# A change to a kernel

A Trainium2 kernel in raw Bass. Each change is traced through the code before it is run; then its result is given, and at the end why.

## The inputs

From the reference program:

~~~python
kernel_name = 'mk_xattn_ffn_d4_seqx_r8_81a8c9'
~~~

The reference program's inputs, by name, type and shape:

~~~text
x: float32 [8, 128, 512]
ctx_4096: float32 [8, 128, 512]
itok_BxS2_0_2047: int32 [8, 128]
mask_1x1xSxS2_ff0: float32 [1, 1, 128, 128]
L0_xattn_Wq: float32 [512, 512]
L0_xattn_Wk: float32 [512, 128]
L0_xattn_Wv: float32 [512, 128]
L0_xattn_Wo: float32 [512, 512]
L0_ffn_gate_t: int32 [1792, 512]
L0_ffn_up_t: int32 [1792, 512]
L0_ffn_down_t: int32 [512, 1792]
L0_ffn_gate_s: float32 [1792]
L0_ffn_up_s: float32 [1792]
L0_ffn_down_s: float32 [512]
L1_xattn_Wq: float32 [512, 4096]
L1_xattn_Wk: float32 [512, 1024]
L1_xattn_Wv: float32 [512, 1024]
L1_xattn_Wo: float32 [4096, 512]
L1_xattn_q_norm_w: float32 [128]
L1_xattn_k_norm_w: float32 [128]
L1_ffn_router_w: float32 [8, 512]
L1_ffn_router_b: float32 [8]
L1_ffn_A: float32 [8, 16, 512]
L1_ffn_Bm: float32 [8, 512, 16]
L2_xattn_Wq: float32 [512, 512]
L2_xattn_Wk: float32 [512, 128]
L2_xattn_Wv: float32 [512, 128]
L2_xattn_Wo: float32 [512, 512]
L2_ffn_W_gate: float32 [512, 8]
L2_ffn_b_gate: float32 [8]
L2_ffn_W_e: float32 [8, 512, 512]
L2_ffn_b_e: float32 [8, 512]
L3_xattn_q_proj_w: float32 [4096, 512]
L3_xattn_k_proj_w: float32 [1024, 512]
L3_xattn_v_proj_w: float32 [1024, 512]
L3_xattn_o_proj_w: float32 [512, 4096]
L3_xattn_q_norm_w: float32 [128]
L3_xattn_k_norm_w: float32 [128]
L3_ffn_base_w: float32 [512, 512]
L3_ffn_base_b: float32 [512]
L3_ffn_A: float32 [64, 512]
L3_ffn_B: float32 [16, 512, 64]
L3_ffn_router_w: float32 [16, 512]
~~~

## The kernel

This version passes the check below. Parts that the changes do not touch are left out, as marked.

~~~python
from contextlib import ExitStack
import numpy as np
import concourse.bass as bass
from concourse import mybir
F32 = mybir.dt.float32
F16 = mybir.dt.float16
BF16 = mybir.dt.bfloat16
I32 = mybir.dt.int32
U32 = mybir.dt.uint32
ALU = mybir.AluOpType
ACT = mybir.ActivationFunctionType
AXX = mybir.AxisListType.X
P = 128
B = 8
S = 128
# ... lines 16 to 19 left out
HPG = 4
# ... lines 21 to 24 left out
UNITS = B * G
FIRST = 6
CHAINS = UNITS + 4
ROUTED2 = 19
WSCALE = 64.0
UNSCALE = 1.0 / WSCALE
# ... lines 31 to 133 left out
TILES, LATE = (2, 1), (0, 1)
# ... lines 135 to 156 left out
def build(nc, ins, out):
    ctx = ExitStack()
    with ctx:
        def sb(name, shape, dt):
            return ctx.enter_context(nc.sbuf_tensor(name, [P] + shape, dt))
        def sem(name):
            return ctx.enter_context(nc.semaphore(name))
        x = sb("x", [B, D], F32)
        xn = sb("xn", [2, D], F32)
        xnT_hi, xnT_lo = sb("xnT_hi", [DC, T], F16), sb("xnT_lo", [DC, T], F16)
        ctxT_hi, ctxT_lo = sb("ctxT_hi", [DC, T], F16), sb("ctxT_lo", [DC, T], F16)
# ... lines 168 to 170 left out
        wgate2_hi, wgate2_lo = sb("wgate2_hi", [DC * 8], F16), sb("wgate2_lo", [DC * 8], F16)
        pos = sb("pos", [B], I32)
        raw = sb("raw", [2, QKV], F32)
        wa_hi, wa_lo = sb("wa_hi", [2, QKV], F16), sb("wa_lo", [2, QKV], F16)
        wo_hi, wo_lo = sb("wo_hi", [2, WOUT], F16), sb("wo_lo", [2, WOUT], F16)
        stats = sb("stats", [B, 6], F32)
        mv = sb("mv", [B, 2], F32)
# ... lines 178 to 192 stand in the diff
        sq_hi, sq_lo = qT_hi[:, 0, :], qT_lo[:, 0, :]
        ones16 = sb("ones16", [1], F16)
        sumsq = sb("sumsq", [2], F32)
        rms_log, rms_r0, rms_t, rms_a = (sb(n, [6], F32) for n in ("rms_log", "rms_r0", "rms_t", "rms_a"))
        rms_r = sb("rms_r", [8, 6], F32)
# ... lines 198 to 201 left out
        masked = sb("masked", [HPG * S], F32)
        bd_hi, bd_lo = sb("bd_hi", [2, 4 * HPG * S], F16), sb("bd_lo", [2, 4 * HPG * S], F16)
        qh_hi, qh_lo = bd_hi, bd_lo
# ... lines 205 to 216 left out
        ident_16, ident_b = sb("ident_16", [P], F16), sb("ident_b", [P], BF16)
# ... lines 218 to 224 left out
        q_parts = hid_flat[:, :].bitcast(F16)
        p16 = hid_flat[:, :].bitcast(F16)
        def p_part(part, h, tiles):
            at = part * tiles * HPG * S
            return p16[:, at:at + tiles * HPG * S].rearrange("p (j h t) -> p j h t", j=tiles, h=HPG)[:, :, h, :]
        def p_turned_slot(s, tiles):
            return 0 if tiles == 2 else s % 2 * 2 * HPG * S
        def p_turned_part(s, part, j, tiles):
            at = p_turned_slot(s, tiles) + (part * tiles + j) * HPG * S
            return pT_flat[:, at:at + HPG * S]
        k_parts = squares[:, 0:256].bitcast(F16)
# ... lines 236 to 270 left out
        def kv_bank(u):
            return bank[(KV, PT0)[u % 2]]
        def quad(q):
            return bank[q][:, :].rearrange("p (b c) -> p b c", b=4)
        bank = [ctx.enter_context(nc.psum_tensor(f"bank{i}", [P, 512], F32)) for i in range(8)]
# ... lines 276 to 287 left out
        def halves16(q):
            return bank[q][:, :].bitcast(F16)
# ... lines 290 to 292 left out
        ident = c("ident")
# ... lines 294 to 301 left out
        x_loaded = [sem(f"x_loaded{i}") for i in range(4)]
        const_loaded, expert_b_loaded, pos_loaded, wgate2_loaded = (
            sem(n) for n in ("const_loaded", "expert_b_loaded", "pos_loaded", "wgate2_loaded"))
        ctx_loaded = [sem(f"ctx_loaded{i}") for i in range(2)]
        raw_loaded = [sem(f"raw_loaded{i}") for i in range(2)]
        hi_split, split_done = sem("hi_split"), sem("split_done")
        ctx_hi_split, ctx_split, wgate2_split = sem("ctx_hi_split"), sem("ctx_split"), sem("wgate2_split")
        qkv_used, out_used = sem("qkv_used"), sem("out_used")
        w_comb_ready = sem("w_comb_ready")
# ... lines 311 to 320 stand in the diff
            sem("w_" + n) for n in ("masked", "rowmax", "max", "inv", "meank", "meanq", "newton", "vlo", "plo",
                                    "qlo", "klo", "olo", "y"))
        (nb_projq, nb_proj, nb_turn_a, nb_turn_b, nb_turn_k, nb_maxT, nb_oT, nb_out) = (
            sem("nb_" + n) for n in ("projq", "proj", "turn_a", "turn_b", "turn_k", "maxT", "oT", "outp"))
        (ng_scores, ng_turned, ng_attn) = (sem("ng_" + n) for n in ("scores", "turned", "attn"))
        (nb_vhi, nb_qhi, nb_khi, nb_qst_a, nb_kst, nb_ohi, ng_exp) = (
            sem(n) for n in ("nb_vhi", "nb_qhi", "nb_khi", "nb_qst_a", "nb_kst", "nb_ohi", "ng_exp"))
        (nb_vlo, nb_rope_q, nb_rope_k, nb_qlo, nb_klo, nb_qst_b, nb_max_hi, nb_max_lo, nb_max_rows, nb_inv, nb_on, nb_olo,
         nb_y, ng_max) = (
            sem(n) for n in ("nb_vlo", "nb_rope_q", "nb_rope_k", "nb_qlo", "nb_klo", "nb_qst_b", "nb_max_hi", "nb_max_lo",
                             "nb_max_rows", "nb_inv", "nb_on", "nb_olo", "nb_y", "ng_max"))
        n_consts, nb_qn, nb_kn, nb_qparts, nb_kparts, ng_plo = (
            sem(n) for n in ("n_consts", "nb_qn", "nb_kn", "nb_qparts", "nb_kparts", "ng_plo"))
        angles, sines = sem("angles"), sem("sines")
        f0_gu, f0_y, f0_silu, f0_hid, f0_split, down_scaled, f0_add = (
            sem("f0_" + n) for n in ("gu", "y", "silu", "hid", "split", "down_scaled", "add"))
        f0_split_hi = sem("f0_split_hi")
        rt_z, rt_copy, rt_step, rt_exp, rt_done = (sem("rt_" + n) for n in ("z", "copy", "step", "exp", "done"))
        mx_mixed, mx_T, mx_hi, mx_lo, mx_y, mx_add, base_b_added = (
            sem("mx_" + n) for n in ("mixed", "T", "hi", "lo", "y", "add", "base_b_added"))
        e_y, e_tmp, e_relu, e_add = (sem("e_" + n) for n in ("y", "tmp", "relu", "add"))
        stored = sem("stored")
        block = ctx.enter_context(nc.Block())
        @block.sync
        def _(sp):
            sp.dma_start(pos[:, :], ins["pos"]).then_inc(pos_loaded, 16)
            for q in range(4):
                sp.dma_start(x[:, 2 * q:2 * q + 2, :], ins["x"][:, 2 * q:2 * q + 2, :]).then_inc(x_loaded[q], 16)
            sp.dma_start(raw[:, 0, :], ins["w_qkv0"][0]).then_inc(raw_loaded[0], 16)
            sp.dma_start(const[:, :], ins["const"]).then_inc(const_loaded, 16)
            def load(k, name, i):
# ... lines 352 to 354 left out
                sp.dma_start(dst, ins[name][i]).then_inc(raw_loaded[k % 2], 16)
            for h in range(2):
                sp.dma_start(ctx_raw[h], ins["ctxT"][h]).then_inc(ctx_loaded[h], 16)
            def load_item(k):
                name, i = ITEMS[k][0:2]
                if k >= 2:
                    sp.wait_ge(split_done, k - 1)
                load(k, name, i)
            def turn_probs(n, s):
                U = n * UNITS + s
                runs = HPG * TILES[n]
                if U:
                    sp.wait_ge(w_attn, U if n == 0 else max(U - 1, UNITS))
                at = p_turned_slot(s, TILES[n])
                sp.wait_ge(w_phi, U + 1)
                sp.dma_start_transpose(pT_flat[:, at:at + runs * S].rearrange("p (r t) -> p r t", r=runs),
                                       p16[:, 0:runs * S]).then_inc(w_turned_hi, 16)
                at += runs * S
                sp.wait_ge(w_plo, U + 1)
                sp.dma_start_transpose(pT_flat[:, at:at + runs * S].rearrange("p (r t) -> p r t", r=runs),
                                       p16[:, runs * S:2 * runs * S]).then_inc(w_turned, 16)
            for k in range(1, FIRST_LOAD[0]):
                load_item(k)
# ... lines 378 to 385 stand in the diff
                if n == 0:
                    for k in range(FIRST_LOAD[0] + len(WIDE_LOADS[0]), FIRST_LOAD[1]):
                        load_item(k)
            sp.wait_ge(mx_add, 2 * B)
            sp.dma_start(out, x[:, :, :]).then_inc(stored, 16)
            sp.wait_ge(stored, 16)
        @block.gpsimd
        def _(pool):
# ... lines 394 to 407 left out
            def roped_k(b):
# ... lines 409 to 411 left out
                pool.tensor_tensor(kn[:, 0:P], ropek_a[:, :], ropek_b[:, :], ALU.add).then_inc(nb_kn, 1)
            def q_lo(b):
                pool.wait_ge(nb_qhi, b + 1)
                pool.tensor_tensor(q_part_slots[:, 1], qn[:, :].rearrange("p (m c d) -> p m c d", m=2, d=ND),
                                   q_part_slots[:, 0], ALU.subtract).then_inc(nb_qparts, 1)
            def k_lo(b):
                pool.wait_ge(nb_khi, b + 1)
                pool.tensor_tensor(k_part_slots[:, 2], kn[:, 0:P].rearrange("p (m c d) -> p m c d", m=2, d=ND),
                                   k_part_slots[:, 0], ALU.subtract).then_inc(nb_kparts, 1)
            def max_lo(n, b):
                BB = n * B + b
                pool.wait_ge(nb_max_hi, BB + 1)
                pool.tensor_tensor(max_slots[:, 1], negmax_n[:, :].rearrange("p (m h) -> p m h", m=2), max_slots[:, 0],
                                   ALU.subtract).then_inc(nb_max_lo, 1)
            def probs_lo(n, j):
# ... lines 427 to 431 left out
                pool.tensor_tensor(lo, p32, hi, ALU.subtract).then_inc(ng_plo, 1)
# ... lines 433 to 454 left out
            pool.tensor_copy(ident_16[:, :], ident)
            pool.tensor_copy(ident_b[:, :], ident)
            pool.tensor_copy(chunk_rows[:, :, :], c("max_chunk").unsqueeze(2).broadcast_to([P, G, P]))
            pool.memset(max_parts[:, :], 0.0)
            for h in range(2):
                pool.wait_ge(ctx_hi_split, h + 1)
                pool.tensor_tensor(ctxT_lo[:, :, h * 512:(h + 1) * 512], ctx_raw[h].rearrange("p (c t) -> p c t", c=DC),
                                   ctxT_hi[:, :, h * 512:(h + 1) * 512], ALU.subtract).then_inc(ctx_split, 1)
# ... lines 463 to 469 left out
            pool.tensor_tensor(wgate2_lo[:, :], wgate2[:, :], wgate2_hi[:, :], ALU.subtract).then_inc(wgate2_split, 1)
# ... lines 471 to 477 left out
        def _(pe):
# ... lines 479 to 486 left out
            def tok(b):
                return slice(b * S, (b + 1) * S)
            def normed(n, early=None):
                for b in range(B):
# ... lines 491 to 495 left out
                    for k in range(DC):
                        mm = pe.transpose(bank[4 + b % 4][:, k * P:(k + 1) * P], xn_slot[b % 4][:, k * P:(k + 1) * P], ident)
# ... lines 498 to 513 left out
            def narrow(n, name, filler):
# ... lines 515 to 539 left out
                def turn_q(b, half):
# ... lines 541 to 557 left out
                    mm.then_inc((nb_turn_a, nb_turn_b)[half], 1)
                def turn_k(b):
                    pe.wait_ge(nb_qst_a, n * B + b + 1)
                    for ch in range(4):
                        mm = pe.transpose(halves16(Q)[:, ch * P:(ch + 1) * P],
                                          k_parts[:, ch * P:(ch + 1) * P], ident_16[:, :])
                    mm.then_inc(nb_turn_k, 1)
                def scores(b, e):
# ... lines 566 to 652 left out
                for j in range(-G, UNITS + 4):
# ... lines 654 to 657 left out
                    if 3 <= g <= 5 and f < B:
                        scores(f, first[g])
                    if 2 <= j <= UNITS + 1:
                        attend(j - 2)
                    if 3 <= g <= 5 and f < B:
                        scores(f, first[g] + 1)
# ... lines 664 to 667 left out
                    if g == 2 and f < B:
                        turn_q(f, 1)
                        turn_k(f)
# ... lines 671 to 674 left out
                    if g in (4, 5) and f < B:
                        scores(f, first[g] + 2)
# ... lines 677 to 765 left out
                down_proj(last, 7)
                pe.wait_ge(f0_gu, 4 * FP)
                pe.sem_inc(qkv_used, 1)
            def wide(n, ln, name, tiles):
# ... lines 770 to 776 stand in the diff
                    for h in range(HPG):
# ... lines 778 to 787 stand in the diff
                        sh, sl_ = (ctxT_hi, ctxT_lo) if j == 0 else (xnT_hi, xnT_lo)
                        mm = passes(kv_bank(s)[:, j * 256:(j + 1) * 256],
# ... lines 790 to 795 stand in the diff
                        pe.wait_ge(w_olo, U - 1)
                    v = (s - 1) % 4
                    mm = passes(bank[O][:, :], [(v_hi[:, v, j * P:(j + 1) * P], v_lo[:, v, j * P:(j + 1) * P],
                                                 p_turned_part(s - 1, 0, j, tiles), p_turned_part(s - 1, 1, j, tiles))
                                                for j in range(tiles)])
                    mm.then_inc(w_attn, 1)
                def project_q(U, s, parts=(0, 1)):
                    p = s + 5
                    half, h, sl = p // 4 % 2, p % 4, (par_a + p // B) % 2
# ... lines 805 to 817 left out
                    where = slice(half * 512, (half + 1) * 512)
                    w = [slice(k * 512 + h * P, k * 512 + (h + 1) * P) for k in range(DC)]
                    mm = passes(q_bank(p)[:, :], [(wa_hi[:, sl, w[k]], wa_lo[:, sl, w[k]], xnT_hi[:, k, where],
                                                 xnT_lo[:, k, where]) for k in range(DC) if k // 2 in parts],
# ... lines 822 to 832 stand in the diff
                        pe.wait_ge(w_meanq, U + 5)
                    for b in range(4):
                        for part, sq in enumerate((sq_hi, sq_lo)):
                            mm = pe.matmul(sum_bank(s + 5)[:, 256 + b:257 + b], sq[:, b * P:(b + 1) * P], ones16[:, :],
                                           start=part == 0, stop=part == 1)
                    mm.then_inc(w_sums, 1)
                def out_proj(U, s, half):
                    early = 2 if tiles == 2 else 2
                    r = (s - 1) % 16
                    sl = (par_o + r // B) % 2
                    if half == 0:
                        if r % B == 0:
                            weights("w_out" + name, (s - 1) // B)
# ... lines 846 to 850 left out
                    mm = passes(y_bank(n, s - 1)[:, :], [(oT_hi[:, h * S:(h + 1) * S], oT_lo[:, h * S:(h + 1) * S],
                                                 wh[:, h, :], wl[:, h, :]) for h in (range(0, early), range(early, HPG))[half]],
                                start=half == 0, stop=half == 1)
                    if half == 1:
                        mm.then_inc(w_out, 1)
                def step(s):
                    U = n * UNITS + s
                    if s < UNITS:
                        scores(U, s)
                    if s < UNITS - 2:
                        project_kv(U, s)
                    if s < UNITS - 4 and tiles == 1:
                        sum_q(U - 1, s - 1)
                    if s >= 1 and not LATE[n]:
                        attend(U, s)
                    if s < UNITS - 2 and (s + 2) % B == B - 1:
                        pe.wait_ge(w_kvproj, U + 3)
# ... lines 868 to 875 stand in the diff
                        out_proj(U - LATE[n], s - LATE[n], 0)
                        out_proj(U - LATE[n], s - LATE[n], 1)
                        if (s - LATE[n] - 1) % B == B - 1:
                            pe.wait_ge(w_out, U - LATE[n])
# ... lines 880 to 899 left out
                project_kv(U - 2, -2)
                sum_q(U - 4, -4)
                project_q(U - 2, -2)
# ... lines 903 to 909 stand in the diff
                    step(s)
            def router(n, ln, wh, wl, cols):
                def logits_of(b):
# ... lines 913 to 923 left out
            def turn_mixed(n, b, chunks):
# ... lines 925 to 927 left out
                for k in range(chunks):
                    at = bank[b % 2 if n == 0 else k // 4]
                    mm = pe.transpose(at[:, k % 4 * P:(k % 4 + 1) * P], mixed[:, b % 2, k * P:(k + 1) * P], ident)
# ... lines 931 to 1055 left out
        def _(act):
            def high(k, p):
# ... lines 1058 to 1065 left out
                src, scale = landed(k, p)
                act.activation(split_to(k, p)[0], src, ACT.Copy, scale=scale).then_inc(hi_split, 1)
            def inverse_roots(n, g):
# ... lines 1069 to 1072 left out
                act.activation(ln_r0[:, lo:hi], ln_log[:, lo:hi], ACT.Exp, scale=-0.5).then_inc(ln_act, 1)
            def tile_high(n, b):
                act.wait_ge(ln_T, n * B + b + 1)
                act.activation(xnT_hi[:, :, b * S:(b + 1) * S],
                               ln_bank(n, b)[:, :].rearrange("p (c t) -> p c t", c=DC), ACT.Copy).then_inc(ln_hi, 1)
            def flow_norm(n, g):
                lo, hi = LN_GROUPS[n][g]
                act.wait_ge(ln_shift, flow_link(n, g) + 1)
                for b in range(lo, hi):
                    if b >= 4:
                        act.wait_ge(ln_T, n * B + b - 3)
                    act.activation(flow_slot[b % 4], x[:, b, :], ACT.Identity, bias=ln_b[:, b:b + 1],
                                   scale=ln_r[:, b:b + 1]).then_inc(ln_norm, 1)
# ... lines 1086 to 1091 left out
            def ctx_high(h):
                act.wait_ge(ctx_loaded[h], 16)
                act.activation(ctxT_hi[:, :, h * 512:(h + 1) * 512], ctx_raw[h].rearrange("p (c t) -> p c t", c=DC),
                               ACT.Copy).then_inc(ctx_hi_split, 1)
            def narrow(n, rope):
                def q_part(b):
# ... lines 1098 to 1100 left out
                    if rope:
                        act.wait_ge(nb_qn, b + 1)
                        src, scale = qn[:, :], 1.0
                    else:
                        act.wait_ge(nb_projq, BB + 1)
                        src, scale = bank[Q][:, :], 0.25 * UNSCALE
                    for slot in (0, 2):
                        op = act.activation(q_part_slots[:, slot], src.rearrange("p (m c d) -> p m c d", m=2, d=ND), ACT.Copy,
                                            scale=scale)
                    op.then_inc(nb_qhi, 1)
                def k_part(b):
# ... lines 1112 to 1114 left out
                    if rope:
                        act.wait_ge(nb_kn, b + 1)
                        src, scale = kn[:, 0:P], 1.0
                    else:
                        src, scale = bank[KV][:, 0:P], UNSCALE
                    for slot in (0, 1):
                        op = act.activation(k_part_slots[:, slot], src.rearrange("p (m c d) -> p m c d", m=2, d=ND), ACT.Copy,
                                            scale=scale)
                    op.then_inc(nb_khi, 1)
                def v_part(b):
# ... lines 1125 to 1130 left out
                    act.activation(vn_hi[:, b % 4, :, 0:ND], bank[KV][:, P:2 * P].rearrange("p (g d) -> p g d", d=ND), ACT.Copy,
                                   scale=UNSCALE).then_inc(nb_vhi, 1)
                def q_rows(b):
# ... lines 1134 to 1137 left out
                    act.activation(qst[:, b % 2, 0:1024], halves16(Q)[:, :], ACT.Copy).then_inc(nb_qst_a, 1)
                def max_hi(b):
# ... lines 1140 to 1144 left out
                    act.activation(max_slots[:, 0], src, ACT.Copy).then_inc(nb_max_hi, 1)
# ... lines 1146 to 1154 left out
                def out_hi(b):
# ... lines 1156 to 1158 left out
                    act.activation(oT_hi[:, :], o_bank(2 * b + 1)[:, :], ACT.Copy).then_inc(nb_ohi, 1)
# ... lines 1160 to 1198 left out
            def gate(v):
# ... lines 1200 to 1204 left out
                act.activation(silu[:, v % 2, :], bank[2 * (v % 2)][:, :], ACT.Silu,
                               scale=c("gate_s")[:, cc:cc + 1]).then_inc(f0_silu, 1)
# ... lines 1207 to 1216 left out
            def wide(n, tiles):
                width = tiles * S
                nr = 4 + tiles
                def queries(p):
                    act.wait_ge(w_qproj, n * UNITS + p + 1)
                    if p:
                        act.wait_ge(w_sums, n * UNITS + p)
                    act.activation(squares[:, 0:512], q_bank(p)[:, :], ACT.Square, scale=UNSCALE)
                    act.activation(sq_hi, q_bank(p)[:, :], ACT.Square, scale=UNSCALE).then_inc(w_sqq, 1)
                    act.activation(qh_hi[:, p // 4 % 2, p % 4 * 512:(p % 4 + 1) * 512], q_bank(p)[:, :], ACT.Copy,
                                   scale=w_comb[:, n:n + 1]).then_inc(w_qhi, 1)
                def root(chain, lo, hi):
                    act.activation(rms_log[:, lo:hi], rms_a[:, lo:hi], ACT.Ln).then_inc(w_log, 1)
                    act.wait_ge(w_log, n * CHAINS + chain)
                    act.activation(rms_r0[:, lo:hi], rms_log[:, lo:hi], ACT.Exp, scale=-0.5).then_inc(w_rms0, 1)
# ... lines 1232 to 1237 stand in the diff
                                       ACT.Square, accum_out=sumsq[:, j:j + 1])
                    kv = kv_bank(u)[:, 0:tiles * 256].rearrange("p (j s) -> p j s", j=tiles)
                    act.activation(v_hi[:, u % 4, 0:width].rearrange("p (j s) -> p j s", j=tiles), kv[:, :, P:2 * P],
                                   ACT.Copy, scale=UNSCALE).then_inc(w_vhi, 1)
                def prologue():
# ... lines 1243 to 1255 left out
                    act.wait_ge(w_kvproj, U + 1)
                    if n:
                        act.wait_ge(w_meank, U)
                    keys_of(0)
# ... lines 1260 to 1274 stand in the diff
                    U = n * UNITS + s
                    chain = n * CHAINS + s + 7
                    par, ring = s % 2, (s // 4 * 4 - 4) % 8
                    has_k, has_q = s < UNITS - 2, s + 4 < UNITS
                    def soft():
                        if s < UNITS:
# ... lines 1281 to 1283 left out
                            for h in range(HPG):
                                bk, at = divmod(h * width, 512)
                                if tiles == 2:
                                    src, scale = bank[S0 + bk][:, at:at + width], rms_r[:, ring + h, s % 4:s % 4 + 1]
                                else:
                                    src, scale = masked[:, h * S:(h + 1) * S], 1.0
                                op = act.activation(probs[:, par, h * width:(h + 1) * width], src, ACT.Exp,
                                                    bias=negmax[:, par, h:h + 1], scale=scale, accum_out=total[:, par, h:h + 1])
                            op.then_inc(w_exp, 1)
                    def keys():
                        if has_k:
                            act.wait_ge(w_kvproj, U + 3)
                            act.wait_ge(w_meank, U + 2)
                            if s >= 2:
                                act.wait_ge(w_attn, U - 1)
                            keys_of(s + 2)
                    def roots():
                        if has_k or has_q:
                            if has_k:
# ... lines 1303 to 1305 left out
                            lo, hi = 0 if has_q else 4, nr if has_k else 4
                            act.activation(rms_log[:, lo:hi], rms_a[:, lo:hi], ACT.Ln).then_inc(w_log, 1)
                            act.wait_ge(w_log, chain)
                            act.activation(rms_r0[:, lo:hi], rms_log[:, lo:hi], ACT.Exp, scale=-0.5).then_inc(w_rms0, 1)
                    def out_hi():
                        if 1 <= s - LATE[n] <= UNITS:
                            act.wait_ge(w_attn, U - LATE[n])
                            if s - LATE[n] >= 2:
                                act.wait_ge(w_out, U - LATE[n] - 1)
                            act.activation(oT_hi[:, :], bank[O][:, :], ACT.Copy).then_inc(w_ohi, 1)
                    def probs_hi():
                        if s < UNITS:
                            act.wait_ge(w_inv, U + 1)
                            if U:
                                act.wait_ge(w_turned_hi, 16 * U)
                            for h in range(HPG):
# ... lines 1322 to 1336 stand in the diff
                        roots()
                    else:
                        out_hi()
                        keys()
                        soft()
# ... lines 1342 to 1351 stand in the diff
                for s in range(UNITS + 1 + LATE[n]):
                    step(s)
            def router(n, E, low, soft):
                if n == 2:
                    for q in range(2):
                        act.wait_ge(rt_done, B + q + 2)
                        act.activation(down[:, 4 * q:4 * q + 4, 0:low], quad(q)[:, :, E:E + low], ACT.Copy,
                                       scale=0.5 * UNSCALE).then_inc(rt_copy, 1)
                elif low:
                    for b in range(B):
                        act.wait_ge(rt_done, n * B + b + 1)
                        act.activation(down[:, b, 0:low], bank[b][:, E:E + low], ACT.Copy, scale=0.5 * UNSCALE).then_inc(rt_copy, 1)
# ... lines 1364 to 1366 left out
            def mix(n, chunks):
                for b in range(B):
# ... lines 1369 to 1371 left out
                    for k in range(0, chunks, 4):
                        w = min(4, chunks - k) * P
                        src = bank[b % 2 if n == 0 else k // 4]
                        op = act.activation(mixT(n, b)[0][:, k * P:k * P + w], src[:, 0:w], ACT.Copy)
# ... lines 1376 to 1378 left out
            def ffn2():
                def relu(r):
# ... lines 1381 to 1386 left out
                    act.activation(hid[:, r % 2, :], ytmp[:, r % 2, :], ACT.Relu, scale=route[:, b, e:e + 1]).then_inc(e_relu, 1)
# ... lines 1388 to 1427 left out
        def _(dve):
            def low(k, p):
                dve.wait_ge(hi_split, PIECES * k + p + 1)
                src, scale = landed(k, p)
                hi, lo = split_to(k, p)
                op = dve.scalar_tensor_tensor(lo, src, scale, hi, ALU.mult, ALU.subtract)
                if p == PIECES - 1:
                    op.then_inc(split_done, 1)
            def scale_down(j):
# ... lines 1437 to 1439 left out
                dve.scalar_tensor_tensor(src, src.bitcast(I32), WSCALE, c("down_s").unsqueeze(1).broadcast_to([P, 2, D]),
# ... lines 1441 to 1469 left out
            def norm_tile(n, b):
                if b >= 4:
                    dve.wait_ge(ln_T, n * B + b - 3)
                if n in (3, 7) and b == 2:
                    dve.wait_ge(w_turned_hi, 16 * (n // 4 + 1) * UNITS)
                    dve.wait_ge(w_turned, 16 * (n // 4 + 1) * UNITS)
# ... lines 1476 to 1482 left out
            def low_part(n, b):
                dve.wait_ge(ln_hi, n * B + b + 1)
                dve.tensor_tensor(xnT_lo[:, :, b * S:(b + 1) * S], ln_bank(n, b)[:, :].rearrange("p (c t) -> p c t", c=DC),
                                  xnT_hi[:, :, b * S:(b + 1) * S], ALU.subtract).then_inc(ln_lo, 1)
# ... lines 1487 to 1530 left out
            def narrow(n, rope):
# ... lines 1532 to 1554 left out
                def kv_part(b):
# ... lines 1556 to 1565 left out
                    dve.scalar_tensor_tensor(vn_lo[:, b % 4, :, 0:ND], heads(bank[KV][:, P:2 * P], G), UNSCALE,
                                             vn_hi[:, b % 4, :, 0:ND], ALU.mult, ALU.subtract).then_inc(nb_vlo, 1)
# ... lines 1568 to 1590 left out
                def k_rows(b):
# ... lines 1592 to 1597 left out
                    for m in range(2):
                        half = slice(m * 64, (m + 1) * 64)
                        op = dve.tensor_copy(kst[half, b % 2, :, m, :], halves16(Q)[half, 0:512].rearrange("p (c t) -> p c t", c=4))
                    op.then_inc(nb_kst, 1)
                def spread_max(b):
# ... lines 1603 to 1606 left out
                    dve.tensor_tensor(max_rows[:, b % 2, :].rearrange("p (h t) -> p h t", h=HPG),
                                      bank[S0][:, :].bitcast(BF16)[:, 0:P].unsqueeze(1).broadcast_to([P, HPG, P]),
                                      c("max_head").unsqueeze(2).broadcast_to([P, HPG, P]), ALU.mult).then_inc(nb_max_rows, 1)
                def normalise(b, half):
                    BB = n * B + b
                    t = 2 * BB + half
                    dve.wait_ge(ng_attn, BB * G + 4 * half + 4)
                    o = o_bank(2 * b + half)[:, 0:16 * (ND + 1)].rearrange("p (h d) -> p h d", h=16)
                    dve.reciprocal(inv_total_n[:, half, :], o[:, :, ND]).then_inc(nb_inv, 1)
# ... lines 1616 to 1618 left out
                    dve.tensor_tensor(heads(on[:, half * 256:(half + 1) * 256], 16), o[:, :, 0:ND],
                                      inv_total_n[:, half, :].unsqueeze(2).broadcast_to([P, 16, ND]), ALU.mult).then_inc(nb_on, 1)
                def out_lo(b):
                    dve.wait_ge(nb_ohi, n * B + b + 1)
                    dve.tensor_tensor(oT_lo[:, :], o_bank(2 * b + 1)[:, :], oT_hi[:, :], ALU.subtract).then_inc(nb_olo, 1)
# ... lines 1624 to 1689 left out
            def hidden(v):
# ... lines 1691 to 1705 left out
                dve.tensor_tensor(hid_lo[:, j % 2, ch, where], hid[:, v % 2, :], hid_hi[:, j % 2, ch, where],
                                  ALU.subtract).then_inc(f0_split, 1)
# ... lines 1708 to 1751 left out
            def wide(n, tiles, eps):
                width = tiles * S
                nr = 4 + tiles
                def refine(s, chain, lo, hi):
                    dve.wait_ge(w_rms0, chain)
                    newton(rms_a[:, lo:hi], rms_r0[:, lo:hi], rms_t[:, lo:hi], rms_r[:, s % 8, lo:hi], w_newton,
                           (chain - 1) * 3)
# ... lines 1759 to 1766 stand in the diff
                                             v_hi[:, v, 0:width].rearrange("p (j s) -> p j s", j=tiles),
                                             ALU.mult, ALU.subtract).then_inc(w_vlo, 1)
                def queries(p):
                    dve.wait_ge(w_sqq, n * UNITS + p + 1)
                    dve.tensor_tensor(sq_lo, squares[:, 0:512], sq_hi, ALU.subtract).then_inc(w_sqlo, 1)
                    dve.wait_ge(w_qhi, n * UNITS + p + 1)
                    piece = slice(p % 4 * 512, (p % 4 + 1) * 512)
# ... lines 1774 to 1782 stand in the diff
                                      ALU.mult, ALU.add).then_inc(w_meanq, 1)
                def mean_keys(s):
                    dve.wait_ge(w_vhi, n * UNITS + s + 3)
                    dve.tensor_scalar(rms_a[:, 4:nr], sumsq[:, 0:tiles], 1.0 / P, eps * WSCALE * WSCALE, ALU.mult,
                                      ALU.add).then_inc(w_meank, 1)
                def prologue():
                    first = n * CHAINS
# ... lines 1790 to 1795 left out
                    for b in range(4 if n == 0 else 6, B):
                        low_part(4 * n + 2, b)
                    mean_q(1)
                    queries(2)
                    refine(-3, first + 2, 0, 4)
                    mean_keys(-2)
                    refine(-2, first + 3, 4, nr)
# ... lines 1803 to 1816 stand in the diff
                def step(s):
                    U = n * UNITS + s
                    chain = n * CHAINS + s + 7
                    par, ring = s % 2, (s // 4 * 4 - 4) % 8
                    has_k, has_q = s < UNITS - 2, s + 4 < UNITS
                    def maxima():
                        if s < UNITS:
                            root = rms_r[:, ring:ring + 4, s % 4]
                            dve.wait_ge(w_scores, U + 1)
                            if s >= 1:
                                dve.wait_ge(w_exp, U)
                            if tiles == 2:
# ... lines 1829 to 1835 left out
                            else:
                                for h in range(HPG):
                                    op = dve.scalar_tensor_tensor(masked[:, h * S:(h + 1) * S], bank[S0][:, h * S:(h + 1) * S],
                                                                  rms_r[:, ring + h, s % 4:s % 4 + 1], c("mask"), ALU.mult, ALU.add)
# ... lines 1840 to 1844 left out
                    def add():
                        if 2 <= s - LATE[n] <= UNITS + 1:
                            dve.wait_ge(w_out, U - LATE[n] - 1)
# ... lines 1848 to 1854 left out
                    def mean_k():
                        if has_k:
                            mean_keys(s)
                    def out_lo():
                        if 1 <= s - LATE[n] <= UNITS:
                            dve.wait_ge(w_ohi, U - LATE[n])
                            dve.tensor_tensor(oT_lo[:, :], bank[O][:, :], oT_hi[:, :], ALU.subtract).then_inc(w_olo, 1)
                    def probs_lo():
                        if s < UNITS:
                            dve.wait_ge(w_phi, U + 1)
                            if U:
                                dve.wait_ge(w_turned, 16 * U)
                            for h in range(HPG):
                                pr = probs[:, par, h * width:(h + 1) * width].rearrange("p (j t) -> p j t", j=tiles)
                                op = dve.scalar_tensor_tensor(p_part(1, h, tiles), pr, inv_total[:, par, h:h + 1],
                                                              p_part(0, h, tiles), ALU.mult, ALU.subtract)
                            op.then_inc(w_plo, 1)
# ... lines 1872 to 1879 stand in the diff
                            mean_q(s + 4)
                        if has_k:
                            mean_k()
                    def roots():
                        if has_k or has_q:
                            refine(s, chain, 0 if has_q else 4, nr if has_k else 4)
                        if has_k:
                            keys(s)
                    def weights_low(s):
                        for k, p in wide_pieces(n, s):
                            low(k, p)
                    maxima()
                    if tiles == 2:
                        add()
# ... lines 1894 to 1904 stand in the diff
                        means()
                        weights_low(s - 1)
# ... lines 1907 to 1913 stand in the diff
                    step(s)
                    t = s - LATE[n]
                    if t >= UNITS - B + 2:
# ... lines 1917 to 1927 left out
            def router(n, E, bias, low, soft, eps):
# ... lines 1929 to 1934 left out
                elif n == 1:
                    dve.wait_ge(rt_z, B + 1)
                    for q in range(2):
                        op = dve.scalar_tensor_tensor(logits[:, 4 * q:4 * q + 4, 0:E], quad(PT0)[:, :, 8 * q:8 * q + 8], UNSCALE,
                                                      bias.unsqueeze(1).broadcast_to([P, 4, E]), ALU.mult, ALU.add)
# ... lines 1940 to 1948 left out
                if soft:
                    route_link(dve.tensor_reduce(rmax[:, :], lg, AXX, ALU.max))
                    route_link(dve.tensor_tensor(rprob[:, :, 0:E], lg, rmax[:, :].unsqueeze(2).broadcast_to([P, B, E]),
                                                 ALU.subtract))
# ... lines 1953 to 1955 left out
                    route_link(dve.tensor_tensor(rprob[:, :, 0:E], expl[:, :, 0:E],
                                                 rinv[:, :].unsqueeze(2).broadcast_to([P, B, E]), ALU.mult))
# ... lines 1958 to 1965 left out
                if soft:
# ... lines 1967 to 1970 left out
                    route_link(dve.tensor_tensor(gates[:, :, :], top[:, :, 0:2],
                                                 ginv[:, :].unsqueeze(2).broadcast_to([P, B, 2]), ALU.mult))
# ... lines 1973 to 1981 left out
            def mix(n, E, R, scale):
                chunks = E * R // P
                def blend(b):
# ... lines 1985 to 1991 left out
                    w = route[:, b, 0:E].unsqueeze(2).broadcast_to([P, E, R])
                    h = (down[:, b, :].rearrange("p (e r) -> p e r", e=E) if E * R == P
                         else down[:, b, 0:R].unsqueeze(1).broadcast_to([P, E, R]))
                    dve.tensor_tensor(m, h, w, ALU.mult).then_inc(mx_mixed, 1)
                def mixed_low(b):
                    dve.wait_ge(mx_hi, n * B + b + 1)
                    hi, lo = mixT(n, b)
                    for k in range(0, chunks, 4):
                        w = min(4, chunks - k) * P
                        src = bank[b % 2 if n == 0 else k // 4]
                        op = dve.tensor_tensor(lo[:, k * P:k * P + w], src[:, 0:w], hi[:, k * P:k * P + w], ALU.subtract)
                    op.then_inc(mx_lo, 1)
                def add(b):
# ... lines 2005 to 2008 left out
                    dve.scalar_tensor_tensor(x[:, b, :], y, scale, x[:, b, :], ALU.mult, ALU.add).then_inc(mx_add, 1)
# ... lines 2010 to 2173 left out
~~~

## The check

Each version is built for the chip and then run in the instruction-level simulator with its race detector on. The run must end, and the outputs must be finite and agree with the reference within bounds. A version can fail by a data race, a semaphore race, a deadlock, NaN or inf, wrong values, a read of memory that it has not written, or a refusal by the build. The simulator fills memory that was never written with NaN and refuses most reads of bytes that still belong to an earlier tile.

## Change 1, to the kernel above

~~~diff
--- before.py
+++ after.py
@@ -178,15 +178,15 @@
         ln_log, ln_r0, ln_t, ln_r = (sb(n, [B], F32) for n in ("ln_log", "ln_r0", "ln_t", "ln_r"))
         ln_a, ln_b = sb("ln_a", [B], F32), sb("ln_b", [B], F32)
         qn = sb("qn", [D], F32)
-        kn_pair = sb("kn", [2, 2 * P], F32)
-        kn = kn_pair[:, 0]
+        kn = sb("kn", [P], F32)
+        k16 = sb("k16", [4 * P], F16)
         probs = sb("probs", [2, HPG * 2 * S], F32)
         pT = sb("pT", [2, 2, HPG * S], F16)
         pT_hi, pT_lo = pT[:, 0], pT[:, 1]
         pT_flat = pT[:, :, :, :].rearrange("p a j r -> p (a j r)")
         v_hi, v_lo = sb("v_hi", [4, 2 * P], F16), sb("v_lo", [4, 2 * P], F16)
         qT_hi, qT_lo = sb("qT_hi", [2, HPG * S], F16), sb("qT_lo", [2, HPG * S], F16)
-        kT_hi, kT_lo = sb("kT_hi", [4 * S], F16), sb("kT_lo", [4 * S], F16)
+        kT = sb("kT", [4 * S], F16)
         oT_hi, oT_lo = sb("oT_hi", [HPG * S], F16), sb("oT_lo", [HPG * S], F16)
         negmax = sb("negmax", [2, HPG], F32)
         squares = sb("squares", [6 * P], F32)
@@ -311,10 +311,10 @@
         ln_stats = sem("ln_stats")
         ln_aggr, ln_est, ln_act, ln_newton, ln_shift, ln_norm, ln_T, ln_hi, ln_lo = (
             sem(n) for n in ("ln_aggr", "ln_est", "ln_act", "ln_newton", "ln_shift", "ln_norm", "ln_T", "ln_hi", "ln_lo"))
-        (w_kvproj, w_qproj, w_kT, w_sums, w_scores, w_attn, w_out) = (
-            sem("w_" + n) for n in ("kvproj", "qproj", "kT", "sums", "scores", "attn", "outp"))
+        (w_kvproj, w_qproj, w_sums, w_scores, w_attn, w_out) = (
+            sem("w_" + n) for n in ("kvproj", "qproj", "sums", "scores", "attn", "outp"))
         w_sqlo = sem("w_sqlo")
-        w_turned_hi, w_turned = sem("w_turned_hi"), sem("w_turned")
+        w_turned_hi, w_turned, w_kturned = sem("w_turned_hi"), sem("w_turned"), sem("w_kturned")
         (w_exp, w_sqq, w_log, w_rms0, w_vhi, w_phi, w_qhi, w_khi, w_ohi) = (
             sem("w_" + n) for n in ("exp", "sqq", "log", "rms0", "vhi", "phi", "qhi", "khi", "ohi"))
         (w_masked, w_rowmax, w_max, w_inv, w_meank, w_meanq, w_newton, w_vlo, w_plo, w_qlo, w_klo, w_olo, w_y) = (
@@ -378,8 +378,20 @@
                 if k == 2:
                     sp.dma_start(expert_b[:, :, :], ins["expert_b"]).then_inc(expert_b_loaded, 16)
                     sp.dma_start(wgate2[:, :], ins["wgate2"]).then_inc(wgate2_loaded, 16)
+            def turn_keys(n, u):
+                U = n * UNITS + u
+                runs = 2 * TILES[n]
+                sp.wait_ge(w_khi, U + 1)
+                sp.wait_ge(w_klo, U + 1)
+                if U:
+                    sp.wait_ge(w_scores, U)
+                sp.dma_start_transpose(kT[:, 0:runs * S].rearrange("p (r t) -> p r t", r=runs),
+                                       k16[:, 0:runs * P]).then_inc(w_kturned, 16)
             for n in range(2):
+                turn_keys(n, 0)
                 for s in range(UNITS):
+                    if s < UNITS - 1:
+                        turn_keys(n, s + 1)
                     turn_probs(n, s)
                     for k in wide_loads(n, s):
                         load_item(k)
@@ -770,7 +782,7 @@
                 par_a, par_o = ITEMS[NUMBER["w_qkv" + name, 0]][4] % 2, ITEMS[NUMBER["w_out" + name, 0]][4] % 2
                 width = tiles * S
                 def scores(U, s):
-                    pe.wait_ge(w_klo, U + 1)
+                    pe.wait_ge(w_kturned, 16 * (U + 1))
                     if s >= 1:
                         pe.wait_ge(w_exp, U)
                     half, b = s // 4 % 2, s % 4
@@ -778,10 +790,13 @@
                         bk, at = divmod(h * width, 512)
                         q = slice(h * 512 + b * S, h * 512 + (b + 1) * S)
                         mm = passes(bank[S0 + bk][:, at:at + width],
-                                    [(qh_hi[:, half, q], qh_lo[:, half, q], kT_hi[:, 0:width], kT_lo[:, 0:width])])
+                                    [(qh_hi[:, half, q], qh_lo[:, half, q], kT[:, 0:width], kT[:, width:2 * width])])
                     mm.then_inc(w_scores, 1)
                 def project_kv(U, s):
                     b, sl = (s + 2) % B, (par_a + (s + 2) // B) % 2
+                    if s >= 0:
+                        pe.wait_ge(w_vlo, U + 1)
+                        pe.wait_ge(w_klo, U + 1)
                     wkh = wa_hi[:, sl, 2048:QKV].rearrange("p (c n) -> p c n", c=DC)
                     wkl = wa_lo[:, sl, 2048:QKV].rearrange("p (c n) -> p c n", c=DC)
                     for j in range(tiles):
@@ -790,6 +805,7 @@
                                     [(sh[:, k, tok(b)], sl_[:, k, tok(b)], wkh[:, k, :], wkl[:, k, :]) for k in range(DC)])
                     mm.then_inc(w_kvproj, 1)
                 def attend(U, s):
+                    pe.wait_ge(w_vlo, U)
                     pe.wait_ge(w_turned_hi, 16 * U)
                     pe.wait_ge(w_turned, 16 * U)
                     if s >= 2:
@@ -822,11 +838,6 @@
                                 start=parts[0] == 0, stop=parts[-1] == 1)
                     if parts[-1] == 1:
                         mm.then_inc(w_qproj, 1)
-                def turn_k(U, s):
-                    pe.wait_ge(w_vlo, U + 2)
-                    for j in range(tiles):
-                        mm = pe.transpose(kv_bank(s + 1)[:, j * P:(j + 1) * P], kn_pair[:, (s + 1) % 2, j * P:(j + 1) * P], ident)
-                    mm.then_inc(w_kT, 1)
                 def sum_q(U, s):
                     pe.wait_ge(w_sqlo, U + 6)
                     if s > -5:
@@ -868,8 +879,6 @@
                         pe.sem_inc(qkv_used, 1)
                     if s + 5 < UNITS:
                         project_q(U, s)
-                    if s < UNITS - 1:
-                        turn_k(U, s)
                     if s < UNITS - 4 and tiles == 2:
                         sum_q(U - 1, s - 1)
                     if s >= 1 + LATE[n]:
@@ -903,7 +912,6 @@
                 sum_q(U - 3, -3)
                 project_q(U - 1, -1, (0,))
                 project_kv(U - 1, -1)
-                turn_k(U - 1, -1)
                 project_q(U - 1, -1, (1,))
                 sum_q(U - 2, -2)
                 for s in range(UNITS + 1 + LATE[n]):
@@ -1232,6 +1240,14 @@
                 def query_root(p, chain):
                     act.wait_ge(w_meanq, n * UNITS + p + 1)
                     root(chain, 0, 4)
+                def keys_hi(u, chain):
+                    act.wait_ge(w_newton, 3 * chain)
+                    if n or u:
+                        act.wait_ge(w_kturned, 16 * (n * UNITS + u))
+                    for j in range(tiles):
+                        op = act.activation(k16[:, j * P:(j + 1) * P], kv_bank(u)[:, 2 * j * P:(2 * j + 1) * P], ACT.Copy,
+                                            scale=rms_r[:, (u - 2) % 8, 4 + j:5 + j])
+                    op.then_inc(w_khi, 1)
                 def keys_of(u):
                     for j in range(tiles):
                         act.activation(squares[:, (4 + j) * P:(5 + j) * P], kv_bank(u)[:, 2 * j * P:(2 * j + 1) * P],
@@ -1260,15 +1276,15 @@
                     act.wait_ge(w_meank, U + 1)
                     root(3, 4, nr)
                     queries(3)
+                    keys_hi(0, n * CHAINS + 3)
                     query_root(2, 4)
-                    act.wait_ge(w_kT, U + 1)
-                    act.activation(kT_hi[:, 0:width], kv_bank(0)[:, 0:width], ACT.Copy).then_inc(w_khi, 1)
                     act.wait_ge(w_kvproj, U + 2)
                     keys_of(1)
                     act.wait_ge(w_meank, U + 2)
                     root(5, 4, nr)
                     queries(4)
                     query_root(3, 6)
+                    keys_hi(1, n * CHAINS + 5)
                     for k, p in wide_pieces(n, -1):
                         high(k, p)
                 def step(s):
@@ -1322,15 +1338,10 @@
                                 pr = probs[:, par, h * width:(h + 1) * width].rearrange("p (j t) -> p j t", j=tiles)
                                 op = act.activation(p_part(0, h, tiles), pr, ACT.Copy, scale=inv_total[:, par, h:h + 1])
                             op.then_inc(w_phi, 1)
-                    def keys_T():
-                        if s < UNITS - 1:
-                            act.wait_ge(w_kT, U + 2)
-                            act.activation(kT_hi[:, 0:width], kv_bank(s + 1)[:, 0:width], ACT.Copy).then_inc(w_khi, 1)
                     if tiles == 2:
                         soft()
                         out_hi()
                         probs_hi()
-                        keys_T()
                         keys()
                         if s + 5 < UNITS:
                             queries(s + 5)
@@ -1342,10 +1353,13 @@
                         roots()
                         if s + 5 < UNITS:
                             queries(s + 5)
-                        keys_T()
+                        if has_k:
+                            keys_hi(s + 2, chain)
                         probs_hi()
                     for k, p in wide_pieces(n, s):
                         high(k, p)
+                    if tiles == 2 and has_k:
+                        keys_hi(s + 2, chain)
                 if n == 0:
                     act.wait_ge(w_comb_ready, 4)
                 prologue()
@@ -1759,8 +1773,6 @@
                     dve.wait_ge(w_newton, chain * 3)
                 def keys(s):
                     kv = kv_bank(s)[:, 0:tiles * 256].rearrange("p (j s) -> p j s", j=tiles)
-                    dve.tensor_tensor(kn_pair[:, s % 2, 0:width].rearrange("p (j d) -> p j d", j=tiles), kv[:, :, 0:P],
-                                      rms_r[:, s % 8, 4:nr].unsqueeze(2).broadcast_to([P, tiles, P]), ALU.mult)
                     v = (s + 2) % 4
                     dve.scalar_tensor_tensor(v_lo[:, v, 0:width].rearrange("p (j s) -> p j s", j=tiles),
                                              kv[:, :, P:2 * P], UNSCALE,
@@ -1774,9 +1786,12 @@
                     dve.scalar_tensor_tensor(qh_lo[:, p // 4 % 2, piece], q_bank(p)[:, :], w_comb[:, n:n + 1],
                                              qh_hi[:, p // 4 % 2, piece], ALU.mult, ALU.subtract).then_inc(w_qlo, 1)
                 def keys_low(s):
-                    dve.wait_ge(w_khi, n * UNITS + s + 2)
-                    dve.tensor_tensor(kT_lo[:, 0:width], kv_bank(s + 1)[:, 0:width], kT_hi[:, 0:width],
-                                      ALU.subtract).then_inc(w_klo, 1)
+                    dve.wait_ge(w_khi, n * UNITS + s + 3)
+                    for j in range(tiles):
+                        op = dve.scalar_tensor_tensor(k16[:, (tiles + j) * P:(tiles + j + 1) * P],
+                                                      kv_bank(s)[:, 2 * j * P:(2 * j + 1) * P], rms_r[:, s % 8, 4 + j:5 + j],
+                                                      k16[:, j * P:(j + 1) * P], ALU.mult, ALU.subtract)
+                    op.then_inc(w_klo, 1)
                 def mean_q(p):
                     dve.wait_ge(w_sums, n * UNITS + p + 1)
                     dve.tensor_scalar(rms_a[:, 0:4], sum_bank(p)[:, 256:260], WSCALE * WSCALE / P, eps * WSCALE * WSCALE,
@@ -1803,14 +1818,15 @@
                     keys(-2)
                     mean_q(2)
                     queries(3)
+                    keys_low(-2)
                     refine(-2, first + 4, 0, 4)
-                    keys_low(-1)
                     mean_keys(-1)
                     refine(-1, first + 5, 4, nr)
                     keys(-1)
                     mean_q(3)
                     queries(4)
                     refine(-1, first + 6, 0, 4)
+                    keys_low(-1)
                     if n == 0:
                         for k, p in wide_pieces(n, -1):
                             low(k, p)
@@ -1872,8 +1888,8 @@
                     def queries_low():
                         if s + 5 < UNITS:
                             queries(s + 5)
-                    def keys_T_low():
-                        if s < UNITS - 1:
+                    def keys_turned_low():
+                        if has_k:
                             keys_low(s)
                     def means():
                         if has_q:
@@ -1894,11 +1910,11 @@
                         inverse()
                         out_lo()
                         probs_lo()
-                        keys_T_low()
                         means()
                         queries_low()
                         roots()
                         weights_low(s)
+                        keys_turned_low()
                     else:
                         add()
                         out_lo()
@@ -1907,7 +1923,7 @@
                         inverse()
                         roots()
                         queries_low()
-                        keys_T_low()
+                        keys_turned_low()
                         probs_lo()
                 prologue()
                 for s in range(UNITS + 2 + LATE[n]):
~~~

### Trace

1. Hunks in order.
- Buffers: `kn_pair` becomes `kn` [P] F32. `k16` [4P] F16 is new. `kT_hi`/`kT_lo` become one `kT` [4S] F16.
- Semaphores: `w_kT` goes and `w_kturned` comes.
- - SP: `turn_keys(n, u)` is added, once for unit 0 and then for s+1 ahead of each `turn_probs(n, s)` but the last.
- PE: `scores` waits on `w_kturned` and reads `kT`. `project_kv` gains `w_vlo`/`w_klo` waits, `attend` gains `w_vlo`, and `turn_k` with its calls goes.
- ACT: `keys_hi(u, chain)` writes `k16` from `kv_bank(u)`. It replaces the inline `kT_hi` copy in the prologue and `keys_T` in both step shapes.
- DVE: `keys` loses the `kn_pair` write, `keys_low(s)` now writes the low half of `k16`, and its calls move.

2. Space and shapes. Per partition, `kn` drops 2048 to 512 bytes, `k16` adds 1024 and `kT` drops 2048 to 1024, so the total shrinks. For tiles=2, `runs` is 4: k16 holds hi0, hi1, lo0, lo1, 128 columns each, and kT receives four transposed blocks. `kT[:, 0:width]` is then hi and `kT[:, width:2 * width]` is lo, with width 256. For tiles=1, runs=2 and width=128 gives the same split. A token-by-feature block becomes feature-by-token, which `scores` needs. The transpose is 2-byte, into SBUF, with 128 partitions and issued from SP, so it meets the Trainium skill's DMA rules. Both transposing users share the SP stream, so the two-stream corruption does not arise.

3. Are the scale operands the right ones? `keys_hi(u)` uses `rms_r[:, (u - 2) % 8, 4 + j:5 + j]`. Unit 0 uses slot 6, written by `refine(-2, first + 3, 4, nr)`, and waits `w_newton` at 3*(n*20+3). Unit 1 uses slot 7 with chain 5, matching `refine(-1, first + 5, 4, nr)`. Step s uses slot s%8 and chain n*20+s+7, as `refine(s, chain, ...)` does. Chains total 6 + 14 = 20 = CHAINS. `keys_low(s)` uses slot s%8 and `kv_bank(s)`, which has the parity of unit s+2. The product kv*rms_r is the value the removed `kn_pair` line made. The DVE form has one PSUM tensor, a [P,1] SBUF scalar and one SBUF tensor, so it is legal.

4. Can k16 be overwritten early? `keys_hi` waits `w_kturned` 16*(n*16+u) before writing unit u, so unit u-1's transpose has landed. For n=1, u=0 that is 256, which is sixteen turns in n=0. DVE writes the low half only after `w_khi` n*16+s+3, the count of unit s+2. `turn_keys` waits on both halves at U+1. Two `w_kturned` DMAs are never in flight together, because the second needs a `w_khi` that needed the first's full 16. That answers the shared-semaphore warning.

5. Can kT be overwritten while read? `if U: sp.wait_ge(w_scores, U)` holds turn u until scores of u-1 are complete. PE reads only after `w_kturned` 16*(U+1). Both directions close.

6. Is the KV bank free for `project_kv(U, s)`? It overwrites unit s's bank. `w_vlo` U+1 covers v_lo of unit s, and `w_klo` U+1 covers both key reads, with v_hi and the squares earlier in those chains. For s = -2 and -1 in n=1, the earlier scores and attends already waited on all such reads.

7. What did the removed waits also imply? Old `scores(s)` waited on a `w_klo` raised in DVE step s-1; the new one is raised in step s-2. Scores of unit 0 need `qh_lo` for p=0..3: the DVE prologue does `queries(3)` before `keys_low(-2)`. Unit 4 needs p=7: step 2 runs `queries_low` (p=7) before `keys_turned_low` in both shapes. Unit 12 needs p=15, done in step 10, where `keys_low(10)` follows. The v_lo order that `turn_k` gave is restored in `attend` by `w_vlo` U. Some of `project_q`'s own waits are in left-out lines and cannot be checked.

8. Deadlock, prologue. ACT does `queries(3)`, then `keys_hi(0)` on newton 9, then `query_root(2, 4)`. DVE does refine first+3, `keys(-2)`, `mean_q(2)`, `queries(3)`, `keys_low(-2)`, then refine first+4. Each wait is met by an earlier entry. `keys_hi(1)` waits for turn 0, which needs klo 1, already issued by DVE; newton 15 also precedes.

9. Deadlock, steps. At step s, ACT's `keys_hi(s+2)` needs turn s+1, which needs scores(s) and, in SP order, `turn_probs(s-1)` and `wide_loads(n, s-1)`. Probs s-1 were made in step s-1. With tiles=2 both wide-piece splits of step s come before the new waits. With tiles=1 ACT's split of step s comes after `keys_hi`, so a load at s-1 that needed step s's pieces would stall. The load table is left out, so no cycle is shown. The last trip is s=13: it makes unit 15, turned at SP trip s=14, and `has_k` then stops both engines together.

10. Does anything order ACT's `keys_hi` against DVE's `keys` on the same bank? After the newton count, DVE runs the v_lo read of `kv_bank(s)` columns P:2P. ACT waits only on `w_newton` and reads columns 0:P of the same bank. For tiles=1, s=11..13, no `queries` stands between ACT's roots and `keys_hi`, so the two reads can start together. The Trainium skill says reads by two engines on one bank and quadrant raise a collision on the chip. There is no write in the pair, so no byte can change by order; whether the check counts a read pair as a conflict is not shown by any printed line.

11. Weighing. Values, slots, counts and queue order close for first, middle and last trips. The open risk is the unordered read pair of step 10, then the unseen load table of step 9. The riskiest new access is SP's rewrite of `kT`, closed by `sp.wait_ge(w_scores, U)`. The likeliest outcome is a pass, and if it fails the likeliest way is a PSUM bank conflict reported as a race.

Verdict before the run: it passes the check (chance of passing: 60 in 100).

### Result

The version failed with a data race.

~~~text
PsumBankConflict: PSUM bank conflict (core 0): Activation READ(bank1) and the earlier DVE READ(bank1) both use PSUM bank 1, partitions 0-31, and nothing orders them: the earlier instruction is DVE instruction #594 and engine Activation is only synchronized with DVE instructions through #593.
Prior Instruction I-26439 : DVE TensorScalarPtr wait:S[w_newton]>=9 out=[dt.float16@v_lo_set:[[1024, 128], [1, 256]]] in=[dt.float32@bank1_set+128:[[512, 128], [256, 2], [1, 128]], 0.015625, dt.float16@v_hi_set:[[1024, 128], [1, 256]]] op0=AluOpType.mult reverse0=False op1=AluOpType.subtract reverse1=False apply_transpose=False is_tensor_scalar_addr=False is_scalar_tensor_tensor=True is_tensor_tensor_scan=False negate_second_output=False  update:S[w_vlo]++1
Current Instruction I-19708 : ACT Activation wait:S[w_newton]>=9 out=[dt.float16@k16_set:[[512, 128], [1, 128]]] in=[dt.float32@bank1_set:[[512, 128], [1, 128]], 0, dt.float32@rms_r_set+40:[[48, 128], [1, 1]], 0] func=ActivationFunctionType.Copy 
~~~

## Trying a fix

Step 10 found it: DVE #594 is the v_lo read that raises `w_vlo`, ACT's is `keys_hi`, and `w_newton` covers only #593. The repair needs `w_vlo` at `n * UNITS + u + 1` inside `keys_hi`, which covers the prologue calls and both step shapes.

~~~diff
--- before.py
+++ after.py
@@ -1243,4 +1243,5 @@
                 def keys_hi(u, chain):
                     act.wait_ge(w_newton, 3 * chain)
+                    act.wait_ge(w_vlo, n * UNITS + u + 1)
                     if n or u:
                         act.wait_ge(w_kturned, 16 * (n * UNITS + u))
~~~

DVE's `keys(u - 2)` raises `w_vlo` to exactly this count when its bank read completes, and `keys_low` still follows through `w_khi`. On DVE that `keys` call stands ahead of every wait on the matching `w_khi`, so the new wait adds no cycle. The first fault may hide others: a load at SP trip s-1 that stalls with tiles=1, or a left-out bank use that relied on `turn_k` for its order. Chance of passing: 66 in 100.

The patched version passed the check.

The run confirms that `w_vlo` orders the two reads in both passes, and neither suspected second fault, a load stall or a lost `turn_k` order, showed; the patched version was not run on a chip. The patch cures the fault and keeps the change. It gives up only the overlap of `keys_hi` with that `v_lo` read. No cycle can arise from the new wait: on DVE, `keys` follows `refine`'s wait on the same `w_newton` count, with no other wait between.

## Why change 1 failed

The Trainium skill's page "PSUM — Partial Sum Buffer" gives the rule: two engines on one bank and quadrant conflict, reads against reads and disjoint columns included; a chip could end with error 1004 and wrong data if the two overlap. Before the change, ACT's key copy waited on `w_kT`, which PE's `turn_k` raised only after `pe.wait_ge(w_vlo, U + 2)`. Removing that hop removed the order.

The trace in hindsight. Step 10 found the right pair and then played it down. It says "There is no write in the pair, so no byte can change by order", and leaves open whether a read pair counts. Colliding reads on a chip can return wrong data, so the quoted claim falls. The printed check names a data race and says nothing of read pairs, so that question was fairly left open.

Step 10 also says "ACT waits only on `w_newton`". That is false for every unit but the first of n=0, where `keys_hi` waits on `w_kturned` too. That count needs only DVE work ahead of the `v_lo` read, so it does not order `keys_hi` after that read.

Step 10 also looked too late, at tiles=1 and s=11..13. The n=0 prologue decides: one `w_newton` count releases both `keys_hi(0, n * CHAINS + 3)` and `keys(-2)`. ACT's preceding `queries(3)` does not help, because it orders nothing after DVE's `keys(-2)`.

Step 3 noted that newton wait as correct for the scale, without asking what else it released. Step 7 listed the order `turn_k` gave through `w_vlo` only for `attend`, and missed that `w_kT` also carried it to ACT. Step 11 named the right failure and still ranked a pass above it.

Steps 3, 4, 9 and 10 also count with UNITS 16 and CHAINS 20. The printed lines make ND 16 (`on` holds 16 heads in 256 columns) and G 8 (`heads(bank[KV][:, P:2 * P], G)` splits 128 columns), so UNITS is 64 and CHAINS is 68. The count called 256 is 1024, the last trip called s=13 is s=61, and s=11..13 is s=59..61. The n=0 prologue count does not depend on this.

To carry over. When a change removes a semaphore hop, check that something still orders every two accesses by different engines to one PSUM bank and quadrant that the hop ordered. Two reads count as well as a read and a write, even on disjoint columns.
